# A change to a kernel

A Trainium2 kernel in raw Bass. Each change is traced through the code before it is run; then its result is given, and at the end why.

## The inputs

From the reference program:

~~~python
kernel_name = 'mk_gnn_resnorm_d4_gnn_r16_31a1ea'
~~~

The reference program's inputs, by name, type and shape:

~~~text
x: float32 [3125, 64]
src: int32 [103125]
dst: int32 [103125]
edge_attr_16: float32 [103125, 16]
edge_type_16: int32 [103125]
edge_type_4: int32 [103125]
edge_weight1: float32 [103125, 1]
L0_gnn_We: float32 [16, 64]
L0_gnn_be: float32 [64]
L0_gnn_W1: float32 [64, 64]
L0_gnn_b1: float32 [64]
L0_gnn_W2: float32 [64, 64]
L0_gnn_b2: float32 [64]
L1_gnn_We1: float32 [64, 128]
L1_gnn_as_e1: float32 [8, 16]
L1_gnn_ad_e1: float32 [8, 16]
L1_gnn_b_e1: float32 [128]
L1_gnn_bn1_g: float32 [128]
L1_gnn_bn1_b: float32 [128]
L1_gnn_We2: float32 [128, 256]
L1_gnn_as_e2: float32 [8, 32]
L1_gnn_ad_e2: float32 [8, 32]
L1_gnn_b_e2: float32 [32]
L1_gnn_Wd1: float32 [32, 128]
L1_gnn_as_d1: float32 [8, 16]
L1_gnn_ad_d1: float32 [8, 16]
L1_gnn_b_d1: float32 [128]
L1_gnn_bn2_g: float32 [128]
L1_gnn_bn2_b: float32 [128]
L1_gnn_Wd2: float32 [128, 512]
L1_gnn_as_d2: float32 [8, 64]
L1_gnn_ad_d2: float32 [8, 64]
L1_gnn_b_d2: float32 [64]
L2_gnn_W: float32 [4, 64, 64]
L2_gnn_b: float32 [4, 64]
L2_gnn_w_ih: float32 [192, 64]
L2_gnn_w_hh: float32 [192, 64]
L2_gnn_b_ih: float32 [192]
L2_gnn_b_hh: float32 [192]
L3_gnn_weight: float32 [16, 64, 64]
~~~

## The kernel

This version passes the check below. Parts that the changes do not touch are left out, as marked.

~~~python
from contextlib import ExitStack
import concourse.bass as bass
from concourse import mybir
ALU = mybir.AluOpType
ACT = mybir.ActivationFunctionType
AX = mybir.AxisListType.X
F32 = mybir.dt.float32
I32 = mybir.dt.int32
BF16 = mybir.dt.bfloat16
N, E, D = 3125, 103125, 64
NB = 25
NP = NB * 128
ACW = NP + 128
NS = 31
HALF = 50
NT = 806
NTP = 812
SP, SL = 116, 896
K = 13
NG = NT // K
# ... lines 21 to 24 left out
SW = 128 * NS
KG = 16
GR = [(c, min(KG, NT - c)) for c in range(0, NT, KG)]
# ... lines 28 to 30 left out
    def __init__(self, sem, step=1):
        self.sem, self.step, self.sent, self.taken = sem, step, 0, 0
    def one(self):
        self.sent += self.step
        return self.sem, self.step
    def now(self):
        return self.sem, self.sent
# ... lines 38 to 40 left out
def build(nc, I, out):
    with ExitStack() as ctx:
# ... lines 43 to 52 left out
        ps = [ctx.enter_context(nc.psum_tensor(f"ps{i}", [128, 512], F32)) for i in range(8)]
        V, A, T = sig("dve_done"), sig("act_done"), sig("pe_done")
# ... lines 55 to 57 left out
        iota = sb("iota", [128, 128])
        ones = sb("ones", [1, 128])
        srcT = sb("srcT_s", [128, NT], I32)
        dstT = sb("dstT_s", [128, NT], I32)
        rel = sb("rel", [128, NT])
# ... lines 63 to 67 left out
        xT = pool[:, 0:NP]
# ... lines 69 to 76 left out
        idx16 = acc4[:, 1, 1536:1536 + NT].bitcast(I32)
        ew = acc4[:, 1, 1536 + NT:1536 + 2 * NT]
# ... lines 79 to 81 left out
        endT = sb("endT", [128, NT])
# ... lines 83 to 95 left out
        brow = arena[0:1, 2000:2000 + NT]
# ... lines 97 to 101 left out
        cnt_d = dram("cnt_d", (NS << 21, 1), BF16)
        cnt4 = cnt_d.rearrange("(b p j c) o -> b p (j c o)", b=NS, p=128, c=128)
        key_d = dram("key_d", (SP, SL))
        flag_d = dram("flag_d", (4096, 2))
        cidx = arena[:, 17500:17500 + NT].bitcast(I32)
        cmul = arena[:, 10816:10816 + NT]
        cval = arena[:, 18306:18306 + 403].bitcast(BF16)
        keyT = arena[:, 10010:10010 + NT]
        et4 = arena[:, 11622:11622 + NT].bitcast(I32)
        ctmp = arena[:, 12428:12428 + NT].bitcast(I32)
        ctil = arena[:, 13234:13234 + NT].bitcast(I32)
# ... lines 113 to 123 left out
        mark = {}
        def barrier():
            for e in (v, a, t, g, s):
                for x in (V, A, T):
# ... lines 128 to 134 left out
        HALVES = ((0, 403), (403, NT))
# ... lines 136 to 163 left out
        def vector_prep():
# ... lines 165 to 186 left out
            for k in range(2):
                v.tensor_copy(cb[:, 8 * k:8 * k + 8], cfl[:, k:k + 1].to_broadcast([SP, 8])).then_inc(*V.one())
# ... lines 189 to 217 left out
            v.tensor_copy(acc[0:D, 0:NP], xT[0:D, :]).then_inc(*V.one())
            v.wait_ge(*const.now())
        def vector_keys():
# ... lines 221 to 223 left out
            v.tensor_tensor(out=k3, in0=d3, in1=d3[:, :, 0:1].to_broadcast([SP, 7, 128]),
# ... lines 225 to 262 left out
        def vector_multiplicity(gi):
            b = gi % 2
            v.wait_ge(krow_in[b].sem, 16 * (gi // 2 + 1))
            for k in range(K):
                c = gi * K + k
                v.scalar_tensor_tensor(out=krow[b][:, 128 * k:128 * k + 128], in0=krow[b][:, 128 * k:128 * k + 128],
                                       scalar=keyT[:, c:c + 1], in1=onec[:, 0:1].to_broadcast([128, 128]),
# ... lines 270 to 292 left out
        def sync_multiplicity(gi):
# ... lines 294 to 299 left out
            row = key_d.rearrange("p j -> (p j)")[gi * K * 128:(gi + 1) * K * 128]
            s.dma_start(krow[b], row.partition_broadcast(128)).then_inc(*krow_in[b].one())
            if gi % 2 == 0:
                s.dma_start(cnt4[gi // 2][:, 0:2 * HALF * 128].rearrange("p (r c) -> p r c", r=8),
                            zero.unsqueeze(1).to_broadcast([128, 8, 1600])).then_inc(*filled.one())
# ... lines 305 to 326 left out
        def gpsimd_prep():
            g.memset(ident[:, :], 0.0).then_inc(*const.one())
            g.iota(iota[:, :], [[1, 128]], base=0, channel_multiplier=0,
# ... lines 330 to 333 left out
            g.iota(ctil, [[1, NT]], base=0, channel_multiplier=0).then_inc(*const.one())
            g.iota(node[:, :], [[128, NB]], base=0, channel_multiplier=1).then_inc(*const.one())
        def sync_prep():
# ... lines 337 to 342 left out
            s.dma_start(xT[0:D, :], I["xT"][:, :]).then_inc(*lists.one())
# ... lines 344 to 354 left out
        def vector_windows(gi):
            s0 = gi * K // 4 * 4
            n = min(16, NT - s0)
            _, vals = nc.values_load_multi_w_load_instructions(
                dstT[0:1, s0:s0 + n], engines=[mybir.EngineType.DVE], min_val=0, max_val=N,
                skip_runtime_bounds_check_because="dstT is clamped to 0..N when it is loaded")
            return vals[gi * K - s0:gi * K - s0 + K]
        def vector_add_windows(gi, FA, o, added):
            regs = vector_windows(gi)
            for c, (k0, m) in enumerate(CHUNKS):
                bk = (NC_ * gi + c) % 6
                v.wait_ge(o["mm"].sem, NC_ * gi + c + 1)
                for i in range(m):
                    win = acc[0:FA, bass.ds(regs[k0 + i], 128)]
                    v.wait_ge(*V.now())
                    if added.sent:
                        v.wait_ge(*added.now())
                    add = v.tensor_tensor(out=win, in0=win, in1=ps[bk][0:FA, 128 * i:128 * i + 128], op=ALU.add)
                    add.then_inc(*(added.one() if i == m - 1 else V.one()))
        def gpsimd_gather(table, idx, gb, arrived, o):
            for gi in range(NG):
                b = gi % GB
                if gi >= GB:
                    g.wait_ge(o["mm"].sem, NC_ * (gi - GB + 1))
                for k in range(K):
                    c = gi * K + k
# ... lines 381 to 391 stand in the diff
            b = gi % 2
            for c, (k0, m) in enumerate(CHUNKS):
                u = NC_ * gi + c
                if u >= 6:
                    t.wait_ge(added.sem, u - 5)
                for i in range(m):
                    mm = t.matmul(ps[u % 6][0:FA, 128 * i:128 * i + 128], msg[:, k0 + i, :], oh[b][:, k0 + i, :],
                                  start=True, stop=True)
                mm.then_inc(*o["mm"].one())
        GB = 4
        def pass_buffers(F):
            gb = [x.rearrange("p (k f) -> p k f", f=F) for x in (
                arena[:, 0:K * F], arena[:, K * F:2 * K * F], ACC[:, 16000:16000 + K * F],
                ACC[:, 16000 + K * F:16000 + 2 * K * F])]
            o0 = 2 * K * F
            oh = [arena[:, o0 + j * K * 128:o0 + (j + 1) * K * 128].rearrange("p (k f) -> p k f", f=128)
                  for j in range(2)]
            return gb, oh
        def pass_signals(name):
            return ({"mm": sig(f"mm_{name}"), "oh": sig(f"oh_{name}"), "msg": sig(f"msg_{name}")},
                    sig(f"added_{name}"), [dsig(f"gathered{j}_{name}") for j in range(GB)])
        def vector_layernorm():
            sq = arena[:, 0:NB * D].rearrange("p (b f) -> p b f", f=D)
            mu, var, rs = small[:, 0:NB], small[:, 32:32 + NB], small[:, 64:64 + NB]
            def br(x):
                return x.unsqueeze(2).to_broadcast([128, NB, D])
# ... lines 418 to 438 left out
        def vector_to_T():
            for j, b0 in enumerate(range(0, NB, 4)):
                nb = min(4, NB - b0)
                v.wait_ge(*t2v.next())
                v.tensor_copy(xT[0:D, 128 * b0:128 * (b0 + nb)], ps[j % 4][0:D, 0:128 * nb]).then_inc(*V.one())
                mark["toT", j] = V.now()
        def tensor_to_T():
            t.wait_ge(*mark["normed"])
            for j, b0 in enumerate(range(0, NB, 4)):
                nb = min(4, NB - b0)
                if j >= 4:
                    t.wait_ge(*mark["toT", j - 4])
                for b in range(b0, b0 + nb):
                    mm = t.transpose(ps[j % 4][0:D, 128 * (b - b0):128 * (b - b0) + 128], xn[:, b, :], ident[:, :])
                mm.then_inc(*t2v.one())
        def vector_add_transposed():
            for j, b0 in enumerate(range(0, NB, 8)):
                nb = min(8, NB - b0)
                v.wait_ge(*t2v.next())
                v.tensor_tensor(out=xn[:, b0:b0 + nb, :], in0=xn[:, b0:b0 + nb, :],
                                in1=ps[j % 4][:, 0:D * nb].rearrange("p (b f) -> p b f", f=D),
                                op=ALU.add).then_inc(*V.one())
        def tensor_add_transposed(src):
            for j, b0 in enumerate(range(0, NB, 8)):
                nb = min(8, NB - b0)
                for b in range(b0, b0 + nb):
                    mm = t.transpose(ps[j % 4][:, D * (b - b0):D * (b - b0) + D], src[0:D, 128 * b:128 * b + 128],
# ... lines 466 to 468 left out
            vector_layernorm()
            vector_to_T()
            scalar_layernorm()
            tensor_to_T()
        We, W1, W2 = wl[0:17, 0:64], wl[0:64, 64:128], wl[0:64, 128:192]
        b1, b2 = wl[0:64, 192:193], wl[:, 200:264]
        w0 = dsig("w0_in")
        ea_in = [dsig("ea0_in"), dsig("ea1_in")]
        pre = sig("l0_pre")
        eam = sig("l0_edge_mm")
        o_m = 2 * K * 64 + 2 * K * 128
        mb = [arena[:, o_m + j * K * 65:o_m + (j + 1) * K * 65].rearrange("p (k f) -> p k f", f=65) for j in range(2)]
        o_e = o_m + 2 * K * 65
        ea = [arena[0:17, o_e + j * K * 128:o_e + (j + 1) * K * 128] for j in range(2)]
        deg, cum, one64 = acc[64:65, 0:NP], xT[64:65, :], onec[64:65, 0:1]
        gb0, oh0 = pass_buffers(64)
        o_l0, added_l0, arrived_l0 = pass_signals("l0")
        def vector_l0():
            v.wait_ge(*V.now())
            v.wait_ge(*key_out.now())
            for j in range(2):
                v.memset(mb[j][:, :, 64:65], 1.0).then_inc(*V.one())
                v.memset(fseg[j][:, 128:129], 0.0).then_inc(*V.one())
            mark["l0_ready"] = V.now()
            v.wait_ge(*w0.now())
            v.tensor_tensor(out=xn[:, :, :], in0=xn[:, :, :], in1=b2.unsqueeze(1).to_broadcast([128, NB, D]),
# ... lines 495 to 501 stand in the diff
                                in1=ps[6][:, :].rearrange("p (k f) -> p k f", f=64), op=ALU.add).then_inc(*V.one())
                v.tensor_tensor(out=gb0[q][:, 8:K, :], in0=gb0[q][:, 8:K, :],
                                in1=ps[7][:, 0:64 * (K - 8)].rearrange("p (k f) -> p k f", f=64),
                                op=ALU.add).then_inc(*V.one())
                mark["l0_pre", gi] = V.now()
                vector_multiplicity(gi)
                if gi < NGR:
                    vector_segments(gi)
                if gi:
                    vector_add_windows(gi - 1, 65, o_l0, added_l0)
            vector_add_windows(NG - 1, 65, o_l0, added_l0)
        def scalar_l0():
            a.wait_ge(*mark["l0_ready"])
            for gi in range(NG):
                b, q = gi % 2, gi % GB
                if gi >= 2:
                    a.wait_ge(o_l0["mm"].sem, NC_ * (gi - 1))
                a.wait_ge(*mark["l0_pre", gi])
                a.activation(mb[b][:, :, 0:64], gb0[q], ACT.Relu).then_inc(*o_l0["msg"].one())
        def tensor_l0():
            t.wait_ge(*w0.now())
            for gi in range(NG):
                b = gi % 2
                t.wait_ge(ea_in[b].sem, 16 * (gi // 2 + 1))
                if gi:
                    t.wait_ge(*mark["l0_pre", gi - 1])
                for k in range(K):
# ... lines 529 to 531 left out
                t.wait_ge(o_l0["oh"].sem, gi + 1)
                t.wait_ge(o_l0["msg"].sem, gi + 1)
                tensor_products(gi, mb[b], oh0, 65, o_l0, added_l0)
        def sync_w0():
            s.dma_start(We[0:16, :], I["L0_gnn_We"][:, :]).then_inc(*w0.one())
            s.dma_start(We[16:17, :], I["L0_gnn_be"].unsqueeze(0)).then_inc(*w0.one())
            s.dma_start(W1, I["L0_gnn_W1"][:, :]).then_inc(*w0.one())
            s.dma_start(W2, I["L0_gnn_W2"][:, :]).then_inc(*w0.one())
            s.dma_start(b1, I["L0_gnn_b1"].unsqueeze(1)).then_inc(*w0.one())
            s.dma_start(b2, I["L0_gnn_b2"].partition_broadcast(128)).then_inc(*w0.one())
        def sync_l0():
            s.wait_ge(*mark["l0_ready"])
            s.wait_ge(*zeroed.now())
            for gi in range(NG):
# ... lines 546 to 548 left out
                s.dma_start(ea[b], I["eaT"][:, gi * K * 128:(gi + 1) * K * 128]).then_inc(*ea_in[b].one())
                sync_multiplicity(gi)
                sync_segments(gi)
        def gpsimd_l0():
            g.wait_ge(*lists.now())
            g.wait_ge(*mark["l0_ready"])
            gpsimd_gather(I["x"], srcT, gb0, arrived_l0, o_l0)
# ... lines 556 to 568 left out
        def vector_l0_end():
            v.wait_ge(*added_l0.now())
            v.tensor_tensor_scan(out=cum, data0=one64.to_broadcast([1, NP]), data1=deg, initial=0.0, op0=ALU.mult,
# ... lines 572 to 591 left out
            for j, b0 in enumerate(range(0, NB, 8)):
                nb = min(8, NB - b0)
                v.wait_ge(*t2v.next())
                v.tensor_tensor(out=xn[:, b0:b0 + nb, :], in0=xn[:, b0:b0 + nb, :],
# ... lines 596 to 598 left out
        def scalar_l0_end():
            for i, (c, w) in enumerate(CHP):
                a.wait_ge(*t2a.next())
                a.activation(xT[0:D, c:c + w], ps[i % 2][0:D, 0:w], ACT.Gelu, bias=b1).then_inc(*A.one())
                mark["gelu", i] = A.now()
        def tensor_l0_end():
# ... lines 605 to 614 left out
            for j, b0 in enumerate(range(0, NB, 8)):
                nb = min(8, NB - b0)
                if j >= 2:
                    t.wait_ge(*mark["mlp", j - 2])
                for b in range(b0, b0 + nb):
                    mm = t.matmul(ps[2 + j % 2][:, D * (b - b0):D * (b - b0) + D], xT[0:D, 128 * b:128 * b + 128], W2,
                                  start=True, stop=True)
                mm.then_inc(*t2v.one())
        EARLY, BESIDE, MERGED, LATE = 25, 48, NS, 24
# ... lines 624 to 675 left out
        def vector_slot_map(gi):
            if gi == 3:
                v.wait_ge(flag_in.sem, 32)
                v.tensor_tensor_scan(out=nrow, data0=onec[0:1, 0:1].to_broadcast([1, SPL]), data1=frs, initial=-1.0,
# ... lines 680 to 683 left out
            elif gi == 7:
                v.wait_ge(*V.now())
                v.tensor_copy(winS[:, 0:NS], nrow[:, 0:SW].rearrange("o (b c) -> o b c", c=128)[:, :, 0]).then_inc(*V.one())
# ... lines 687 to 692 left out
        def vector_slot_nodes():
            v.wait_ge(*t2v.next())
            v.tensor_copy(relS[:, 0:NS], ps[7][:, 0:NS]).then_inc(*V.one())
            v.wait_ge(*V.now())
            v.tensor_tensor(out=relS[:, 0:NS], in0=relS[:, 0:NS], in1=ps[6][:, 0:NS], op=ALU.subtract).then_inc(*V.one())
            v.wait_ge(*V.now())
        def tensor_slot_nodes():
            t.wait_ge(*tile_out.now())
            for b in range(NS):
                t.matmul(ps[7][:, b:b + 1], nrow[:, 128 * b:128 * b + 128], onec[0:1, 0:1], start=True, stop=True)
            mm = t.matmul(ps[6][:, 0:NS], ones[0:1, 0:128], nrow[:, 0:SW].rearrange("o (b c) -> o b c", c=128)[:, :, 0],
# ... lines 704 to 708 left out
        def gat(name, kin, C, dst, following, bn):
# ... lines 710 to 714 left out
            nout = 128 if dst is None else C
            S, R = {16: (4, 3), 32: (2, 3), 64: (2, 2)}[C]
# ... lines 717 to 726 left out
            chunks = [(b0, min(CB, NB - b0)) for b0 in range(0, NB, CB)]
# ... lines 728 to 733 left out
            p0, p1 = EARLY + (BESIDE + MERGED) * layer, NT - BESIDE - MERGED - LATE
# ... lines 735 to 743 left out
            def sync_table():
# ... lines 745 to 749 left out
                for b0, n in STORES:
                    for i, (c0, m) in enumerate(chunks):
                        if c0 < b0 + n and c0 + m > b0:
                            s.wait_ge(*mark["row_h", i])
                    s.dma_start(ht[128 * b0:128 * (b0 + n), :].rearrange("(b p) f -> p b f", p=128),
                                hb[:, b0:b0 + n, :]).then_inc(*tab.one())
# ... lines 756 to 759 left out
            def vector_table():
# ... lines 761 to 774 left out
                for i, (b0, n) in enumerate(chunks):
                    if i % 2:
                        v.wait_ge(*t2v.next())
                        v.tensor_copy(hb[:, b0:b0 + n, 8:RW],
# ... lines 779 to 788 left out
            def scalar_table():
                for i, (b0, n) in enumerate(chunks):
                    if i % 2 == 0:
                        a.wait_ge(*t2a.next())
                        a.activation(hb[:, b0:b0 + n, 8:RW],
                                     ps[BK[i % 7]][:, 0:n * HC].rearrange("p (b f) -> p b f", f=HC),
                                     ACT.Copy).then_inc(*A.one())
                        mark["row_h", i] = A.now()
            def tensor_table():
                t.wait_ge(*weights)
                t.wait_ge(*mark["wa"])
                for b in range(NB):
                    mm = t.matmul(ps[4][:, 16 * b:16 * b + 16], xT[0:kin, 128 * b:128 * b + 128], wa,
                                  start=True, stop=True)
                mm.then_inc(*t2v.one())
                for i, (b0, n) in enumerate(chunks):
                    if i >= 7:
                        t.wait_ge(*mark["row_h", i - 7])
                    for b in range(b0, b0 + n):
                        mm = t.matmul(ps[BK[i % 7]][:, HC * (b - b0):HC * (b - b0 + 1)], xT[0:kin, 128 * b:128 * b + 128],
# ... lines 809 to 831 left out
            OHT = 24 if C == 64 else 32
# ... lines 833 to 851 left out
            def vector_edge_onehot(c, n):
# ... lines 853 to 855 left out
                v.tensor_tensor(out=ohr[:, k:k + n, :], in0=iota[:, :].unsqueeze(1).to_broadcast([128, n, 128]),
                                in1=rel[:, c:c + n].unsqueeze(2).to_broadcast([128, n, 128]),
# ... lines 858 to 884 left out
            def vector_edge_weights(gi):
# ... lines 886 to 888 left out
                v.tensor_tensor(out=rows[:, :, 0:8], in0=ps[6][:, 0:8 * n].rearrange("p (k h) -> p k h", h=8),
                                in1=wsT[:, c:c + n].unsqueeze(2).to_broadcast([128, n, 8]), op=ALU.mult).then_inc(*V.one())
                v.tensor_tensor(out=rows[:, :, mxc:mxc + 8],
                                in0=ps[6][:, 128:128 + 8 * n].rearrange("p (k h) -> p k h", h=8),
                                in1=endT[:, c:c + n].unsqueeze(2).to_broadcast([128, n, 8]), op=ALU.mult).then_inc(*V.one())
                v.wait_ge(*V.now())
                for c1, m in halves(gi):
                    j = c1 - c
                    for q in range(j, j + m, PIECE):
                        n_ = min(PIECE, j + m - q)
                        gv = rows[:, q:q + n_, 8:RW].rearrange("p k (h c) -> p k h c", h=8)
                        v.tensor_tensor(out=gv, in0=gv,
                                        in1=rows[:, q:q + n_, 0:8].unsqueeze(3).to_broadcast([128, n_, 8, C]),
# ... lines 902 to 929 left out
            def scalar_slots(tile, reg):
                last = tile % S == S - 1 or tile == NT - 1
# ... lines 932 to 935 left out
                else:
                    a.wait_ge(*A.now())
                win = A5[0:M, :, tile:SPL]
                pl = planes(tile)
                if C == 64:
                    a.activation(win[:, 0:4, bass.ds(reg, 128)], pl[0].rearrange("p (i c) -> p i c", c=128),
                                 ACT.Copy).then_inc(*A.one())
                    a.activation(win[:, 4, bass.ds(reg, 128)], pl[1], ACT.Copy).then_inc(*(tile_out if last else A).one())
                else:
                    a.activation(win[:, 0:NPL, bass.ds(reg, 128)], pl[0].rearrange("p (i c) -> p i c", c=128),
                                 ACT.Copy).then_inc(*(tile_out if last else A).one())
            def scalar_pass():
                a.wait_ge(*mark["sums_zero"])
                scalar_exp(0)
                for gi in range(NGR):
                    c, n = GR[gi]
                    _, regs = nc.values_load_multi_w_load_instructions(
                        dstT[0:1, c:c + n], engines=[mybir.EngineType.Activation], min_val=0, max_val=N,
                        skip_runtime_bounds_check_because="dstT is clamped to 0..N when it is loaded")
# ... lines 955 to 971 left out
            def tensor_tile(tile):
# ... lines 973 to 977 left out
                pl, oh = planes(tile), ohr[:, tile % OHT, :]
                for i in range(NPL):
                    o = pl[i // 4][:, 128 * (i % 4):128 * (i % 4) + 128]
                    mm = t.matmul(o, gbr[:, tile % RT, M * i:M * i + M], oh, start=True, stop=True)
                if tile % S == S - 1 or tile == NT - 1:
# ... lines 983 to 996 left out
            def gpsimd_pass():
                g.wait_ge(*tab.now())
                for gi in range(NGR):
                    c0, n = GR[gi]
                    for c in range(c0, c0 + n):
# ... lines 1002 to 1006 left out
                        if layer == 3:
                            scatter_counts(p0 + (p1 - p0) * c // NT, p0 + (p1 - p0) * (c + 1) // NT)
                g.wait_ge(*tile_out.now())
                s0 = p0 if layer < 3 else p1
                scatter_counts(s0, s0 + BESIDE)
            def gpsimd_merge():
                s0 = (p0 if layer < 3 else p1) + BESIDE
                for b in range(NS):
                    g.wait_ge(slot_mm.sem, smm0 + b + 1)
                    scatter_counts(s0 + b, s0 + b + 1)
                if layer == 3:
                    scatter_counts(s0 + NS, NT)
# ... lines 1019 to 1048 left out
            def sync_slots():
# ... lines 1050 to 1054 left out
                if dst is not None:
                    s.dma_start(small[0:C, 0:1], dst[1].unsqueeze(1)).then_inc(*gat_b.one())
                else:
                    for j, x in enumerate(bn):
                        s.dma_start(small[:, j:j + 1], x.unsqueeze(1)).then_inc(*bn_in.one())
                s.wait_ge(*mark["shares"])
                if following is not None:
# ... lines 1062 to 1095 left out
            def blocks(j):
                return range(4 * j, min(4 * j + 4, NS)) if 0 <= j < len(CHS) else ()
            def vector_merge():
# ... lines 1099 to 1101 left out
                for j in range(len(CHS) + 1):
# ... lines 1103 to 1109 left out
                    for b in blocks(j - 1):
                        if b >= 2:
                            v.wait_ge(slot_mm.sem, smm0 + b - 1)
                        v.tensor_tensor(out=shot[b % 2], in0=iota[:, :], in1=relS[:, b:b + 1].to_broadcast([128, 128]),
# ... lines 1114 to 1116 left out
                vector_slot_add(NS - 1)
            held = {}
            def vector_slot_add(b):
                if b % 16 == 0:
                    n = min(16, NS - b)
# ... lines 1122 to 1129 left out
            def scalar_merge():
                for b in range(NS):
# ... lines 1132 to 1134 left out
                    a.activation(ybuf[b % 2][:, 0:nout], ps[3 + b % 2][:, 0:nout], ACT.Copy).then_inc(*turn_out.one())
# ... lines 1136 to 1142 left out
            def tensor_merge_slots():
# ... lines 1144 to 1165 left out
                tensor_node(NS - 1)
            def vector_mean():
                if dst is not None:
# ... lines 1169 to 1183 left out
        def batchnorm():
# ... lines 1185 to 1187 left out
            o = xT[:, 0:N]
            def vector_bn():
# ... lines 1190 to 1214 left out
                v.memset(xT[:, N:NP], 0.0).then_inc(*V.one())
                mark["bn_scale"] = V.now()
            def scalar_bn():
# ... lines 1218 to 1220 left out
                a.activation(o, x, ACT.Relu, bias=p[:, 2:3], scale=p[:, 5:6]).then_inc(*A.one())
# ... lines 1222 to 1224 left out
        gat("a", 64, 16, None, (128, 32, I[L + "We2"], I[L + "as_e2"], I[L + "ad_e2"]),
            (I[L + "b_e1"], I[L + "bn1_g"], I[L + "bn1_b"]))
        batchnorm()
        gat("b", 128, 32, (xT, I[L + "b_e2"]), (32, 16, I[L + "Wd1"], I[L + "as_d1"], I[L + "ad_d1"]), None)
        gat("c", 32, 16, None, (128, 64, I[L + "Wd2"], I[L + "as_d2"], I[L + "ad_d2"]),
            (I[L + "b_d1"], I[L + "bn2_g"], I[L + "bn2_b"]))
        batchnorm()
        gat("d", 128, 64, (xT, I[L + "b_d2"]), None, None)
        vector_add_transposed()
        tensor_add_transposed(xT)
        norm_and_transpose()
        barrier()
        idx_in, w2 = dsig("idx_in"), dsig("w2_in")
        for dst_, src_ in ((ew, "ewT"), (idx16, "et16T")):
            s.dma_start(dst_, I[src_][:, :]).then_inc(*idx_in.one())
        wc = wl[0:D + 1, 0:256]
        wih, whh = wl[0:D, 256:448], wl[0:D, 448:640]
        bih, bhh, brz = wl[0:D, 640:643], wl[0:D, 643:646], wl[0:D, 646:648]
        r_, z_, n_ = (gates[:, 512 * j:512 * (j + 1)].rearrange("p (a c) -> p a c", a=2) for j in range(3))
        NCOL = (NB + 1) // 2
        table = arena[:, 0:9600].bitcast(BF16).rearrange("p (b t k f) -> p b t k f", t=4, k=3, f=D)
        rest = [arena[:, 9600 + 256 * j:9856 + 256 * j] for j in range(2)]
        hot = [arena[:, 10112 + 128 * j:10240 + 128 * j] for j in range(2)]
        ysum = [arena[:, 10368 + 64 * j:10432 + 64 * j] for j in range(2)]
        ring = [x.bitcast(BF16).rearrange("p (j c) -> p j c", c=128) for x in (
            arena[:, 10550:13750], arena[:, 13750:16950], *(
# ... lines 1251 to 1256 stand in the diff
            s.dma_start(wc[D:D + 1, :], I["L2_gnn_b"].rearrange("t e -> (t e)").unsqueeze(0)).then_inc(*w2.one())
            s.dma_start(wih, I["L2_wih"][:, :]).then_inc(*w2.one())
            s.dma_start(whh, I["L2_whh"][:, :]).then_inc(*w2.one())
            s.dma_start(bih, I["L2_bih"][:, :]).then_inc(*w2.one())
            s.dma_start(bhh, I["L2_bhh"][:, :]).then_inc(*w2.one())
        def vector_l2_prep():
            v.wait_ge(*idx_in.now())
            v.scalar_tensor_tensor(out=idx16, in0=srcT[:, :], scalar=16.0, in1=idx16, op0=ALU.mult,
                                   op1=ALU.add).then_inc(*V.one())
            v.wait_ge(*w2.now())
            v.memset(xT[D:D + 1, :], 1.0).then_inc(*V.one())
            v.tensor_tensor(out=brz, in0=bih[:, 0:2], in1=bhh[:, 0:2], op=ALU.add).then_inc(*V.one())
            mark["w2"] = V.now()
        sync_l2_prep()
        vector_l2_prep()
        barrier()
        tb4 = [dsig(f"table_out{j}") for j in range(4)]
        def block_buffers(width):
            return [arena[:, j * width:(j + 1) * width] for j in range(4)]
        def bank_of(b, i, per):
            return 4 + (per * b + i) % 4
        def vector_block(b, width, per, base):
            hb, j = block_buffers(width), b % 4
            for i, c in enumerate(range(0, width, 512)):
                if (b + i) % 2:
                    v.wait_ge(*t2v.next())
# ... lines 1283 to 1285 left out
                    v.tensor_copy(hb[j][:, c:c + w], ps[bank_of(b, i, per)][:, 0:w]).then_inc(*V.one())
                    mark["blk", b, i] = V.now()
        def scalar_block(b, width, per, base):
            hb, j = block_buffers(width), b % 4
            for i, c in enumerate(range(0, width, 512)):
                if not (b + i) % 2:
                    a.wait_ge(*t2a.next())
                    if b >= 4:
                        a.wait_ge(tb4[j].sem, base[j] + 16 * (b // 4))
                    w = min(512, width - c)
                    a.activation(hb[j][:, c:c + w], ps[bank_of(b, i, per)][:, 0:w], ACT.Copy).then_inc(*A.one())
                    mark["blk", b, i] = A.now()
        def tensor_block(b, wts, kin, width, per):
            for i, c in enumerate(range(0, width, 512)):
                w = min(512, width - c)
                n = per * b + i
                if n >= 4:
                    t.wait_ge(*mark["blk", (n - 4) // per, (n - 4) % per])
                t.matmul(ps[bank_of(b, i, per)][:, 0:w], xT[0:kin, 128 * b:128 * b + 128], wts[:, c:c + w], start=True,
                         stop=True).then_inc(*(t2v if (b + i) % 2 else t2a).one())
        def sync_block(b, tb, width, per):
            for i in range(per):
                s.wait_ge(*mark["blk", b, i])
            s.dma_start(tb[128 * b:128 * b + 128, :], block_buffers(width)[b % 4]).then_inc(*tb4[b % 4].one())
        gate2v, gate2a = sig("gate_pe_for_dve"), sig("gate_pe_for_act")
        def vector_gate(i):
# ... lines 1312 to 1318 stand in the diff
            v.wait_ge(*gate2v.next())
            v.scalar_tensor_tensor(out=r, in0=ph, scalar=bhh[:, 2:3], in1=r, op0=ALU.add, op1=ALU.mult).then_inc(*V.one())
            v.wait_ge(*V.now())
            v.tensor_tensor(out=r, in0=r, in1=pi, op=ALU.add).then_inc(*V.one())
            mark["rn", i] = V.now()
            v.wait_ge(*a2v.next())
            v.tensor_tensor(out=h, in0=h, in1=n, op=ALU.subtract).then_inc(*V.one())
            v.wait_ge(*V.now())
            v.tensor_tensor(out=h, in0=h, in1=z, op=ALU.mult).then_inc(*V.one())
            v.wait_ge(*V.now())
            v.tensor_tensor(out=h, in0=h, in1=n, op=ALU.add).then_inc(*V.one())
            mark["h", i] = V.now()
# ... lines 1331 to 1337 stand in the diff
                a.wait_ge(*mark["h", i - 2])
            a.activation(r, prz[0:D, 0:w], ACT.Sigmoid, bias=brz[:, 0:1]).then_inc(*A.one())
# ... lines 1340 to 1350 stand in the diff
                t.matmul(o, wih[:, 64 * q:64 * q + 64], x, start=True, stop=False)
                mm = t.matmul(o, whh[:, 64 * q:64 * q + 64], h, start=False, stop=True)
            mm.then_inc(*gate2a.one())
            t.matmul(pih[0:D, 0:w], wih[:, 128:192], x, start=True, stop=True)
            t.matmul(pih[0:D, 256:256 + w], whh[:, 128:192], h, start=True, stop=True).then_inc(*gate2v.one())
        def table_stage(tb, wts, kin, width, per):
            base = [x.sent for x in tb4]
            for b in range(NB):
                vector_block(b, width, per, base)
            for b in range(NB):
                scalar_block(b, width, per, base)
            for b in range(NB):
# ... lines 1363 to 1401 stand in the diff
            gpsimd_gather(tb.rearrange("n (t e) -> (n t) e", e=D), idx, gb, arrived, o)
        row_mm, row_high, row_rest = sig("row_mm"), sig("row_high"), sig("row_rest")
        row_mid, row_low = sig("row_mid"), sig("row_low")
# ... lines 1405 to 1422 stand in the diff
            a.activation(table[:, b, :, 1, :], rest[b % 2].rearrange("p (t f) -> p t f", f=D),
                         ACT.Copy).then_inc(*row_mid.one())
        def vector_row_low(r0, b):
            v.wait_ge(row_mid.sem, r0 + b + 1)
            v.tensor_tensor(out=table[:, b, :, 2, :], in0=rest[b % 2].rearrange("p (t f) -> p t f", f=D),
                            in1=table[:, b, :, 1, :], op=ALU.subtract).then_inc(*row_low.one())
        def sync_counts(stp):
            if stp == 0:
                s.wait_ge(*counted.now())
            for q in range(2 * NS):
                u = 2 * NS * stp + q
                if u >= NR:
                    s.wait_ge(half_mm.sem, u - NR + 1)
                s.dma_start(ring[u % NR],
                            cnt4[q // 2][:, (q % 2) * HALF * 128:(q % 2 + 1) * HALF * 128].rearrange(
                                "p (j c) -> p j c", c=128)).then_inc(*cnt_in[u % NR].one())
        def tensor_merge(stp, b):
            m = NS * stp + b
            t.wait_ge(y_sum.sem, m + 1)
            if b >= 2:
                t.wait_ge(win_add.sem, m - 1)
            t.matmul(ps[2 + b % 2][0:D, 0:128], ysum[b % 2], hot[b % 2], start=True, stop=True).then_inc(*merge_mm.one())
        def tensor_counts(stp):
            t.wait_ge(row_low.sem, NB * (stp + 1))
            for b in range(NS):
                if b >= 2:
                    t.wait_ge(y_sum.sem, NS * stp + b - 1)
                for h in range(2):
                    u = 2 * (NS * stp + b) + h
                    t.wait_ge(cnt_in[u % NR].sem, 16 * (u // NR + 1))
                    for i in range(HALF):
                        j = HALF * h + i
                        mm = t.matmul(ps[b % 2][:, 0:192], ring[u % NR][:, i, :],
                                      table[:, j % NB, j // NB, :, :].rearrange("p k f -> p (k f)"),
                                      start=(j == 0), stop=(j == 2 * HALF - 1))
# ... lines 1458 to 1463 stand in the diff
            if win_add.sent:
                v.wait_ge(*win_add.now())
            w = acc[0:D, bass.ds(reg, 128)]
            v.tensor_tensor(out=w, in0=w, in1=ps[2 + b % 2][0:D, 0:128], op=ALU.add).then_inc(*win_add.one())
        def vector_counts(stp):
            v.memset(acc[0:D, :], 0.0).then_inc(*V.one())
            v.wait_ge(*V.now())
            for b in range(NS + 1):
                if b < NS:
                    if b >= 2:
                        v.wait_ge(merge_mm.sem, NS * stp + b - 1)
                    v.tensor_tensor(out=hot[b % 2], in0=iota[:, :], in1=relS[:, b:b + 1].to_broadcast([128, 128]),
                                    op=ALU.is_equal).then_inc(*V.one())
                    v.wait_ge(half_mm.sem, 2 * (NS * stp + b + 1))
                    v.tensor_reduce(out=ysum[b % 2], in_=ps[b % 2][:, 0:192].rearrange("p (k f) -> p f k", k=3),
                                    axis=AX, op=ALU.add).then_inc(*y_sum.one())
                if b % 16 == 1:
                    n = min(16, NS - b + 1)
                    _, regs = nc.values_load_multi_w_load_instructions(
                        winS[0:1, b - 1:b - 1 + n], engines=[mybir.EngineType.DVE], min_val=0, max_val=NP,
# ... lines 1484 to 1519 stand in the diff
                    vector_row_low(0, b - 1)
                if b < NB:
                    vector_row_rest(0, b)
        def scalar_first_table():
            for b in range(NB):
                scalar_row_high(0, b)
                scalar_row_mid(0, b)
        def tensor_first_table():
            for b in range(NB):
                tensor_row(0, b)
        vector_first_table()
        scalar_first_table()
        tensor_first_table()
# ... lines 1533 to 1543 stand in the diff
        norm_and_transpose()
        barrier()
        w3 = wl[0:D, 0:1024]
        w3_in = dsig("w3_in")
        s.dma_start(w3, I["L3_W"][:, :]).then_inc(*w3_in.one())
        t.wait_ge(*w3_in.now())
# ... lines 1550 to 1556 stand in the diff
        tensor_add_transposed(acc)
        vector_add_transposed()
        vector_layernorm()
        scalar_layernorm()
        stored = dsig("stored")
        s.wait_ge(*mark["normed"])
        s.dma_start(out[0:24 * 128, :].rearrange("(b p) f -> p b f", p=128), xn[:, 0:24, :]).then_inc(*stored.one())
        s.dma_start(out[24 * 128:N, :], xn[0:N - 24 * 128, 24, :]).then_inc(*stored.one())
        s.wait_ge(*stored.now())
def kernel(**inputs):
    import numpy as np
    import concourse.bacc as bacc
    from concourse.bass_utils import run_bass_kernel_spmd as run
    nc = bacc.Bacc("TRN2", target_bir_lowering=False, num_devices=1)
    a = {k: np.asarray(v) for k, v in inputs.items()}
    arr = {}
    def pad(v, n, fill=0):
        return np.concatenate([v, np.full((n - v.shape[0],) + v.shape[1:], fill, v.dtype)])
    def lay_t(v, fill=0):
        return pad(v, NT * 128, fill).reshape(NT, 128).T
    arr["srcT"] = lay_t(a["src"])
    dpad = np.concatenate([np.full(1, -1, a["dst"].dtype), pad(a["dst"], NGR * KG * 128 + 1, N)])
    rows = np.stack([dpad[t * 128:t * 128 + 130] for t in range(NGR * KG)])
    arr["dstR"] = np.repeat(rows.reshape(NGR, KG, 1, 130), 8, axis=2).reshape(NGR, 8 * KG, 130)
    nxt = rows[:NT, 2:].copy()
    nxt[:, 127] = -1
# ... lines 1583 to 1599 left out
    arr["xT"] = arr["x"].T
    ea = pad(a["edge_attr_16"], NT * 128).T
    arr["eaT"] = np.concatenate([ea, np.ones((1, NT * 128), ea.dtype)])
# ... lines 1603 to 1618 left out
~~~

## The check

Each version is built for the chip and then run in the instruction-level simulator with its race detector on. The run must end, and the outputs must be finite and agree with the reference within bounds. A version can fail by a data race, a semaphore race, a deadlock, NaN or inf, wrong values, a read of memory that it has not written, or a refusal by the build. The simulator fills memory that was never written with NaN and refuses most reads of bytes that still belong to an earlier tile.

## Change 1, to the kernel above

~~~diff
--- before.py
+++ after.py
@@ -381,11 +381,11 @@
                     g.indirect_dma_start(
                         out=gb[b][:, k, :], out_offset=None, in_=table,
                         in_offset=bass.IndirectOffsetOnAxis(ap=idx[:, c:c + 1], axis=0)).then_inc(*arrived[b].one())
-        def vector_onehot(gi, oh, o):
+        def vector_onehot(gi, oh, o, count):
             b = gi % 2
             if gi >= 2:
                 v.wait_ge(o["mm"].sem, NC_ * (gi - 1))
-            v.tensor_tensor(out=oh[b], in0=iota[:, :].unsqueeze(1).to_broadcast([128, K, 128]),
+            v.tensor_tensor(out=oh[b], in0=count.unsqueeze(1).to_broadcast([128, K, 128]),
                             in1=rel[:, gi * K:(gi + 1) * K].unsqueeze(2).to_broadcast([128, K, 128]),
                             op=ALU.is_equal).then_inc(*o["oh"].one())
         def tensor_products(gi, msg, oh, FA, o, added):
@@ -495,7 +495,7 @@
                             op=ALU.add).then_inc(*V.one())
             for gi in range(NG):
                 q = gi % GB
-                vector_onehot(gi, oh0, o_l0)
+                vector_onehot(gi, oh0, o_l0, iota[:, :])
                 v.wait_ge(eam.sem, gi + 1)
                 v.wait_ge(arrived_l0[q].sem, 16 * K * (gi // GB + 1))
                 v.tensor_tensor(out=gb0[q][:, 0:8, :], in0=gb0[q][:, 0:8, :],
@@ -1251,6 +1251,8 @@
                 ACC[:, 2 * ACW + 3200 * j:2 * ACW + 3200 * (j + 1)] for j in range(4)))]
         NR = len(ring)
         cnt_in = [dsig(f"cnt{j}_in") for j in range(NR)]
+        REACH = (NT + 126) // 128 + 1
+        GATE_AT = {2 * i + 2 + REACH: i for i in range(NCOL - 2)}
         half_mm, y_sum, merge_mm, win_add = sig("half_mm"), sig("slot_sum"), sig("merge_mm"), sig("window_add")
         def sync_l2_prep():
             s.dma_start(wc[0:D, :], I["L2_W"][:, :]).then_inc(*w2.one())
@@ -1312,7 +1314,7 @@
             j, c = i % 2, 256 * i
             w = min(256, NP - c)
             h = xT[0:D, c:c + w]
-            pih = ps[2 * j + 1]
+            pih = ps[5 + 2 * j]
             pi, ph = pih[0:D, 0:w], pih[0:D, 256:256 + w]
             r, z, n = r_[:, j, 0:w], z_[:, j, 0:w], n_[:, j, 0:w]
             v.wait_ge(*a2v.next())
@@ -1331,7 +1333,7 @@
         def scalar_gate(i):
             j, c = i % 2, 256 * i
             w = min(256, NP - c)
-            prz = ps[2 * j]
+            prz = ps[4 + 2 * j]
             r, z, n = r_[:, j, 0:w], z_[:, j, 0:w], n_[:, j, 0:w]
             a.wait_ge(*gate2a.next())
             if i >= 2:
@@ -1340,11 +1342,12 @@
             a.activation(z, prz[0:D, 256:256 + w], ACT.Sigmoid, bias=brz[:, 1:2]).then_inc(*a2v.one())
             a.wait_ge(*mark["rn", i])
             a.activation(n, r, ACT.Tanh, bias=bih[:, 2:3]).then_inc(*a2v.one())
-        def tensor_gate(i):
+        def tensor_gate(i, s0):
             j, c = i % 2, 256 * i
             w = min(256, NP - c)
             h, x = xT[0:D, c:c + w], acc[0:D, c:c + w]
-            prz, pih = ps[2 * j], ps[2 * j + 1]
+            prz, pih = ps[4 + 2 * j], ps[5 + 2 * j]
+            t.wait_ge(win_add.sem, s0 + min(2 * i + 1 + REACH, NS))
             if i >= 2:
                 t.wait_ge(*mark["rn", i - 2])
             for q, o in ((0, prz[0:D, 0:w]), (1, prz[0:D, 256:256 + w])):
@@ -1363,39 +1366,42 @@
                 tensor_block(b, wts, kin, width, per)
             for b in range(NB):
                 sync_block(b, tb, width, per)
-        def vector_step_pass(o, added, arrived, oh, gb, weigh):
+        def vector_step_pass(o, added, oh):
             v.wait_ge(*V.now())
             for x in tb4:
                 v.wait_ge(*x.now())
             v.memset(acc[0:D, :], 0.0).then_inc(*V.one())
+            count = ps[7][:, 0:128]
+            v.tensor_copy(count, iota[:, :]).then_inc(*V.one())
+            v.wait_ge(*V.now())
             mark["step_ready"] = V.now()
             for gi in range(NG):
-                b = gi % GB
-                vector_onehot(gi, oh, o)
-                if weigh:
-                    v.wait_ge(arrived[b].sem, 16 * K * (gi // GB + 1))
-                    v.tensor_tensor(out=gb[b], in0=gb[b],
-                                    in1=ew[:, gi * K:(gi + 1) * K].unsqueeze(2).to_broadcast([128, K, D]),
-                                    op=ALU.mult).then_inc(*o["msg"].one())
+                vector_onehot(gi, oh, o, count)
                 if gi:
                     vector_add_windows(gi - 1, D, o, added)
             vector_add_windows(NG - 1, D, o, added)
             v.wait_ge(*added.now())
-        def tensor_step_pass(o, added, arrived, oh, gb, weigh):
+        def scalar_step_pass(o, arrived, gb):
+            a.wait_ge(*mark["step_ready"])
             for gi in range(NG):
                 b = gi % GB
+                a.wait_ge(arrived[b].sem, 16 * K * (gi // GB + 1))
+                for k in range(K):
+                    c = gi * K + k
+                    a.activation(gb[b][:, k, :], gb[b][:, k, :], ACT.Copy,
+                                 scale=ew[:, c:c + 1]).then_inc(*(o["msg"] if k == K - 1 else A).one())
+        def tensor_step_pass(o, added, oh, gb):
+            for gi in range(NG):
                 t.wait_ge(o["oh"].sem, gi + 1)
-                if weigh:
-                    t.wait_ge(o["msg"].sem, gi + 1)
-                else:
-                    t.wait_ge(arrived[b].sem, 16 * K * (gi // GB + 1))
-                tensor_products(gi, gb[b], oh, D, o, added)
+                t.wait_ge(o["msg"].sem, gi + 1)
+                tensor_products(gi, gb[gi % GB], oh, D, o, added)
             t.wait_ge(*added.now())
-        def edge_pass(name, tb, idx, weigh):
+        def edge_pass(name, tb, idx):
             gb, oh = pass_buffers(D)
             o, added, arrived = pass_signals(name)
-            vector_step_pass(o, added, arrived, oh, gb, weigh)
-            tensor_step_pass(o, added, arrived, oh, gb, weigh)
+            vector_step_pass(o, added, oh)
+            scalar_step_pass(o, arrived, gb)
+            tensor_step_pass(o, added, oh, gb)
             for x in tb4:
                 g.wait_ge(*x.now())
             g.wait_ge(*mark["step_ready"])
@@ -1405,18 +1411,18 @@
         def tensor_row(r0, b):
             if b >= 4:
                 t.wait_ge(row_rest.sem, r0 + b - 3)
-            t.matmul(ps[4 + b % 4][:, 0:256], xT[0:D + 1, 128 * b:128 * b + 128], wc, start=True,
+            t.matmul(ps[b % 4][:, 0:256], xT[0:D + 1, 128 * b:128 * b + 128], wc, start=True,
                      stop=True).then_inc(*row_mm.one())
         def scalar_row_high(r0, b):
             a.wait_ge(row_mm.sem, r0 + b + 1)
-            a.activation(table[:, b, :, 0, :], ps[4 + b % 4][:, 0:256].rearrange("p (t f) -> p t f", f=D),
+            a.activation(table[:, b, :, 0, :], ps[b % 4][:, 0:256].rearrange("p (t f) -> p t f", f=D),
                          ACT.Copy).then_inc(*row_high.one())
         def vector_row_rest(r0, b):
             if b >= 2:
                 v.wait_ge(row_low.sem, r0 + b - 1)
             v.wait_ge(row_high.sem, r0 + b + 1)
             v.tensor_tensor(out=rest[b % 2].rearrange("p (t f) -> p t f", f=D),
-                            in0=ps[4 + b % 4][:, 0:256].rearrange("p (t f) -> p t f", f=D),
+                            in0=ps[b % 4][:, 0:256].rearrange("p (t f) -> p t f", f=D),
                             in1=table[:, b, :, 0, :], op=ALU.subtract).then_inc(*row_rest.one())
         def scalar_row_mid(r0, b):
             a.wait_ge(row_rest.sem, r0 + b + 1)
@@ -1458,6 +1464,8 @@
                     mm.then_inc(*half_mm.one())
                     if h == 0 and b:
                         tensor_merge(stp, b - 1)
+                if b in GATE_AT:
+                    tensor_gate(GATE_AT[b], NS * stp)
             tensor_merge(stp, NS - 1)
         def vector_window(stp, b, reg):
             v.wait_ge(merge_mm.sem, NS * stp + b + 1)
@@ -1484,36 +1492,40 @@
                         skip_runtime_bounds_check_because="node numbers of slots, counted up from 0")
                 if b:
                     vector_window(stp, b - 1, regs[(b - 1) % 16])
-            mark["sums"] = win_add.now()
-        def vector_gates(last, r0):
-            for i in range(NCOL):
-                vector_gate(i)
+                if b - 1 in GATE_AT:
+                    vector_gate(GATE_AT[b - 1])
+        TAIL = (((0, 4), NCOL - 2), ((4, 8), NCOL - 1), ((8, NB), None))
+        def vector_tail(last, r0):
+            for (b0, b1), i in TAIL:
                 if not last:
-                    for b in range(max(2 * i - 2, 0), min(2 * i, NB)):
-                        vector_row_low(r0, b)
-                    for b in range(2 * i, min(2 * i + 2, NB)):
-                        vector_row_rest(r0, b)
-            if not last:
-                for b in range(2 * NCOL - 2, NB):
-                    vector_row_low(r0, b)
+                    for b in range(b0, b1 + 1):
+                        if b < b1:
+                            vector_row_rest(r0, b)
+                        if b > b0:
+                            vector_row_low(r0, b - 1)
+                if i is not None:
+                    vector_gate(i)
         def scalar_gates(last, r0):
-            for i in range(NCOL):
+            for i in GATE_AT.values():
                 scalar_gate(i)
+            for (b0, b1), i in TAIL:
                 if not last:
-                    for b in range(2 * i, min(2 * i + 2, NB)):
+                    for b in range(b0, b1):
                         scalar_row_high(r0, b)
-                    for b in range(2 * i, min(2 * i + 2, NB)):
                         scalar_row_mid(r0, b)
-        def tensor_gates(last, r0):
-            t.wait_ge(*mark["sums"])
-            tensor_gate(0)
-            for i in range(NCOL):
-                if i + 1 < NCOL:
-                    tensor_gate(i + 1)
+                if i is not None:
+                    scalar_gate(i)
+        def tensor_tail(last, stp, r0):
+            for (b0, b1), i in TAIL:
                 if not last:
-                    t.wait_ge(*mark["h", i])
-                    for b in range(2 * i, min(2 * i + 2, NB)):
+                    for b in range(b0, b1):
+                        if b % 2 == 0:
+                            t.wait_ge(*mark["h", b // 2])
+                        if b == 2:
+                            t.wait_ge(win_add.sem, NS * (stp + 1))
                         tensor_row(r0, b)
+                if i is not None:
+                    tensor_gate(i, NS * stp)
         def vector_first_table():
             for b in range(NB + 1):
                 if b:
@@ -1533,11 +1545,11 @@
         for stp in range(5):
             last, r0 = stp == 4, NB * (stp + 1)
             vector_counts(stp)
+            vector_tail(last, r0)
             tensor_counts(stp)
+            tensor_tail(last, stp, r0)
             sync_counts(stp)
-            vector_gates(last, r0)
             scalar_gates(last, r0)
-            tensor_gates(last, r0)
         barrier()
         vector_add_transposed()
         tensor_add_transposed(xT)
@@ -1550,7 +1562,7 @@
         tb = dram("t3", (NP, 1024))
         table_stage(tb, w3, D, 1024, 2)
         barrier()
-        edge_pass("l3", tb, idx16, True)
+        edge_pass("l3", tb, idx16)
         v.tensor_scalar(acc[0:D, 0:NP], acc[0:D, 0:NP], 0.0, None, ALU.max).then_inc(*V.one())
         mark["relu3"] = V.now()
         t.wait_ge(*mark["relu3"])
~~~

### Trace

1. Hunks in order.
- `vector_onehot` takes `count` as in0 in place of `iota`; the l0 caller passes `iota[:, :]`.
- `REACH`, `GATE_AT` are added.
- Gates move from ps[0..3] to ps[4..7]; `tensor_gate` gains a `win_add` wait.
- l3 pass: an iota copy in ps[7]; the `ew` multiply moves from vector to scalar; waits on `arrived` and `msg` move with it.
- Table rows move from ps[4..7] to ps[0..3].
- Gates 0..10 are issued inside `tensor_counts` and `vector_counts`; `TAIL` handles rows and gates 11, 12; `mark["sums"]` goes.
- Step loop: vector counts and tail are traced, then PE, sync, scalar.

2. Constants. NT=806, so REACH = 932//128+1 = 8. NCOL=13, so GATE_AT = {10:0, 12:1, ..., 30:10}. Gate i waits `win_add` at 31·stp + min(2i+9, 31): 9 for i=0, 19 for i=5, 29 for i=10, 31 for 11 and 12.

3. Are acc columns 256i..256i+255 final at that value? Slots follow the sorted edges, and `nrow` is a running count of new nodes from -1. On that reading a slot fails to open a node only at a tile boundary, at most 805 times, so node(s) ≥ s-805. SW=3968 against 3125+805 fits this; the flag construction is left out. Block b's window starts at ≥ 128b-805. The first block not waited for is b=2i+9: 256i+1152-805 = 256i+347, above 256i+255. Later windows, 128 wide, miss the gate's columns. If trailing slots stop opening nodes, they repeat the last node, near 3125, which lies in gate 12, and that gate waits for all 31. With concrete window addresses the PE read and later vector adds do not overlap.

4. Can PE block on `win_add` inside the counts? Gate 0 after PE b=10 needs windows 0..8. Window 8 runs in vector iteration 9, which needs merge 8, issued by PE inside b=9. Middle: gate 5 at b=20 needs 19 windows, the last in vector iteration 19 from the merge in PE b=19. Last: gate 10 at b=30 needs window 28, vector iteration 29, merge in PE b=29. All precede the gate on PE.

5. Vector side. `if b - 1 in GATE_AT` puts gate 0 in iteration 11, after window 10 and after `y_sum` 11. Iteration 11 needs half_mm for block 11, which PE issues after gate 0. PE b=13 needs y_sum 12, incremented before gate 0 in iteration 11. PE gate 2 (b=14) needs rn 0 from iteration 11; vector's gate 0 needs only PE gate 0 and scalar gate 0. Gate 10 runs in iteration 31 after window 30, whose merge comes on PE after gate 10. Scalar runs 0..10 in order, each waiting h i-2. No cycle.

6. Marks at trace time. `tensor_gate` reads rn i-2 and `tensor_tail` reads h; both are set by vector_counts and vector_tail, now traced first in the same step. `scalar_gate` is traced last. The gate signals hand out values by `next()`, traced before the increments as in the earlier order. `mark["sums"]` was used in the removed function; no printed line still reads it.

7. Gate banks. Gate i uses ps[4+2j], ps[5+2j]. Reuse at i+2 waits rn i, which follows the vector's a2v wait (scalar read both halves of prz) and its own reads of pih. Across steps, gate 0 waits this step's `win_add`, whose chain starts with a memset and `v.wait_ge(*V.now())`, after gate 12's h. r_, z_, n_ reuse follows the same chain. The counts use ps[0,1] and merges ps[2,3], so no bank is shared, and each gate sits after a closed accumulation group.

8. Row banks in the tail. Row 0 writes ps[0], last read by the reduce of block 30; `tensor_merge(30)` waited y_sum 31. Row 1 in ps[1] is covered likewise. Rows 2, 3 use ps[2], ps[3], read by windows 30 and 29: `if b == 2: t.wait_ge(win_add.sem, NS * (stp + 1))` covers both. Rows ≥4 wait row_rest r0+b-3, meaning rest(b-4), which itself waited row_high(b-4). The next step's counts wait row_low at 25·(stp+1), so ps[0..3] are free then, and the table is complete. Scalar's overwrite of `table` waits row_mm, whose matmul is behind the counts on PE; the Trainium skill's TensorE page has matmuls complete in program order.

9. Tail schedule.
- Vector group (0,4): rest 0; rest 1, low 0; rest 2, low 1; rest 3, low 2; low 3; gate 11.
- Scalar: high 0, mid 0, ..., mid 3; gate 11.
- PE: rows 0..3, gate 11 (needs rn 9), row 4.

rest(2) needs row_low r0+1: low 0 came earlier. high(1) follows mid(0), which needs only rest(0). Group (4,8): row 4 needs row_rest r0+1 and h 2; gate 12 needs rn 10. Group (8,25): low 24 at b=25; row 24 waits h 12. Total rows 25, so the row sems keep stepping by NB. When `last`, only gates 11 and 12 run. No wait cycle appears.

10. In-place h in xT and the acc memset. Previous rows that read xT precede gate 0 on PE, and vector writes h after gate2v. The next memset of acc follows gate 12's gate2v, which is on the last matmul. Ordered.

11. l3 count tile. `v.tensor_copy(count, iota[:, :])` writes fp32 into ps[7], followed by `v.wait_ge(*V.now())`. Products use `ps[u % 6]`, so bank 7 has no other user; `table_stage` used it, but a barrier stands between. `vector_onehot` then has one PSUM and one SBUF input; the PSUM page's limit of one PSUM tensor input on VectorE is met. Values equal iota.

12. Scalar multiply. Every gb tile is gathered, scaled per k by `ew[:, c:c+1]` through ACT.Copy, and only k=12 increments msg. A per-partition pointer scale is allowed, and the affine precedes the function. Does msg cover k=0..11? ScalarE is strict FIFO by the Trainium skill, and the passing `scalar_gate` already relies on it: r increments A, z increments a2v, and vector then uses r. So the fault is not shown. Counts: msg reaches gi+1 per group, 62 at the end; arrived waits 208·(gi//4+1), the 13 DMAs per slot use.

13. Gather reuse: slot b waits mm of gi-4, behind PE's msg wait, behind the activations. gb[0,1] overlap block buffers; the gathers wait tb4 and step_ready, and scalar follows arrived. oh writes follow vector's tb4 waits. `ew` has the same bytes and loader as before, behind barriers.

14. Weighing. The riskiest access is the PE read of acc while vector still adds later windows; the wait of `s0 + min(2 * i + 1 + REACH, NS)` closes it with a margin of 91 columns. What remains is the omitted slot-map code and how the detector treats register-held windows. No fault stands; the forecast is a pass.

Verdict before the run: it passes the check (chance of passing: 87 in 100).

### Result

The version passed the check. It also gave the right result on a Trainium2 chip.

## Why change 1 passed

A near version failed with a data race:

~~~text
PsumBankConflict: PSUM bank conflict (core 0): PE WRITE(ps3) and the earlier DVE READ(ps3) both use PSUM bank 3, partitions 0-31, and nothing orders them: the earlier instruction is DVE instruction #5740 and engine PE is only synchronized with DVE instructions through #5739.
Prior Instruction I-93370 : DVE TensorTensor out=[dt.float32@ACC_set:R[DVE_tmp_93373][[20320, 64], [1, 128]]] in=[dt.float32@ACC_set:R[DVE_tmp_93373][[20320, 64], [1, 128]], dt.float32@ps3_set:[[512, 64], [1, 128]]] op=AluOpType.add  update:S[window_add]++1
[cut]
~~~

From that version to this one:

~~~diff
--- before.py
+++ after.py
@@ -1522,4 +1522,6 @@
                         if b % 2 == 0:
                             t.wait_ge(*mark["h", b // 2])
+                        if b == 2:
+                            t.wait_ge(win_add.sem, NS * (stp + 1))
                         tensor_row(r0, b)
                 if i is not None:
~~~

The tightest place is the reuse of ps[2] and ps[3]. `tensor_row` now writes `ps[b % 4]`, so rows 2 and 3 of the tail land in the banks that `tensor_merge` fills and `vector_window` reads. Windows 30 and 29 are the last readers of ps[2] and ps[3].

Before the rows, PE has waited only for `y_sum` 31 and `win_add` 29 of the step (`tensor_merge(30)`). Neither covers window 29: vector iteration 30 increments `y_sum` in the reduce and only then runs that window. The `h` marks 0 and 1 are older still, and the full wait inside `tensor_gate(11)` comes after rows 0..3. So `if b == 2: t.wait_ge(win_add.sem, NS * (stp + 1))` alone covers both reads.

The near version lacks exactly those two lines. Its message names a PE write of ps3 against DVE #5740, a window add on ps3 with `window_add`++1, PE synchronized through #5739. That is likely row 3 against window 29, with the reduce as #5739.

The deciding rule is in the message and on the PSUM page: two engines on one bank and quadrant must be ordered. That page calls such a collision a hardware error; no chip run of the near version is shown.

The trace in hindsight. The forecast was right. Step 8 decided it: it paired rows 2 and 3 with windows 30 and 29 and quoted the wait that orders them, the same line the near version lacks. Recounted, step 6 is wrong on one signal: `scalar_gates` is now traced after `tensor_counts` and `tensor_tail`, so the `gate2a.next()` calls are traced after their increments, not before them as in the earlier order. PE and ScalarE still take the gates in the same order 0..12, and the run raised nothing there. Step 1 is loose on `msg`: its increment moves to ScalarE, but the wait on it stays on PE.

Step 3 leaned on left-out slot-map code for its 91-column margin, and step 14 left open how the detector treats register-held windows; the simulator pass settles both for these inputs only. Step 12 rested on ScalarE's strict FIFO queue for the first 12 activations, which the skill states for the queue rather than for completion; the run raised no race there.

Step 14 ranked the `acc` read above the bank reuse; the near run shows that the bank reuse needed its wait.

To carry over. When matmul outputs move to PSUM banks that another phase has just used, find the last reader of each bank and check that a PE wait covers that very instruction, not only an earlier one on the same engine.
